# A change to a kernel

A Trainium2 kernel in Tile for eight cores. Each change is traced through the code before it is run; then its result is given, and at the end why.

## The inputs

From the reference program:

~~~python
kernel_name = 'mk_macaron_d1_jaxref_r8_2dfe1f'
_drawn_inputs = setup_float32
def setup_float32(seed: int=0):
    np.random.seed(seed)
    _w = jnp.asarray
    def _L0_attn_setup():
        import jax, jax.numpy as jnp
        import numpy as np
        HEADS = 16
        DIM_HEAD = 64
        SEG = 64
        THETA = 10000.0
        NEG_INF = -1e+30
        def _rotate_half(t):
            t2 = t.reshape(*t.shape[:-1], t.shape[-1] // 2, 2)
            return jnp.stack((-t2[..., 1], t2[..., 0]), axis=-1).reshape(t.shape)
        key = jax.random.key(0)
        ks = jax.random.split(key, 4)
        b, n, d = (2, 512, 128)
        dim_inner = HEADS * DIM_HEAD
        seq = jax.random.normal(ks[0], (b, n, d), dtype=jnp.float32)
        g_norm = jnp.ones((d,), dtype=jnp.float32)
        W_qkv = jax.random.normal(ks[1], (d, 3 * dim_inner), dtype=jnp.float32) * d ** (-0.5)
        W_out = jax.random.normal(ks[2], (dim_inner, d), dtype=jnp.float32) * dim_inner ** (-0.5)
        pm = jax.random.normal(ks[3], (2, HEADS, 16, DIM_HEAD), dtype=jnp.float32) * 0.02
        return {'seq': seq, 'g_norm': g_norm, 'W_qkv': W_qkv, 'W_out': W_out, 'pm': pm}
    _L0_attn_in = _L0_attn_setup()
    def _L0_ffn_setup():
        import jax, jax.numpy as jnp
        import numpy as np
        D_MODEL = 128
        N_EXPERTS = 8
        TOP_K = 2
        HIDDEN = 4 * D_MODEL
        key = jax.random.key(0)
        ks = jax.random.split(key, 6)
        B, S = (2, 256)
        x = jax.random.normal(ks[0], (B, S, D_MODEL), dtype=jnp.float32)
        shared_w1 = jax.random.normal(ks[1], (HIDDEN, D_MODEL), dtype=jnp.float32) * 0.02
        shared_w2 = jax.random.normal(ks[2], (D_MODEL, HIDDEN), dtype=jnp.float32) * 0.02
        experts_w1 = jax.random.normal(ks[3], (N_EXPERTS, HIDDEN, D_MODEL), dtype=jnp.float32) * 0.02
        experts_w2 = jax.random.normal(ks[4], (N_EXPERTS, D_MODEL, HIDDEN), dtype=jnp.float32) * 0.02
        gate_w = jax.random.normal(ks[5], (N_EXPERTS, D_MODEL), dtype=jnp.float32) * 0.02
        return {'x': x, 'shared_w1': shared_w1, 'shared_w2': shared_w2, 'experts_w1': experts_w1, 'experts_w2': experts_w2, 'gate_w': gate_w}
    _L0_ffn_in = _L0_ffn_setup()
    _d = {'L0_attn_seq': _L0_attn_in['seq'], 'L0_attn_g_norm': _L0_attn_in['g_norm'], 'L0_attn_W_qkv': _L0_attn_in['W_qkv'], 'L0_attn_W_out': _L0_attn_in['W_out'], 'L0_attn_pm': _L0_attn_in['pm'], 'L0_ffn_shared_w1': _L0_ffn_in['shared_w1'], 'L0_ffn_shared_w2': _L0_ffn_in['shared_w2'], 'L0_ffn_experts_w1': _L0_ffn_in['experts_w1'], 'L0_ffn_experts_w2': _L0_ffn_in['experts_w2'], 'L0_ffn_gate_w': _L0_ffn_in['gate_w']}
    _x0 = _d['L0_attn_seq']
    _d['L0_attn_seq'] = jax.random.normal(jax.random.fold_in(jax.random.key(0), 1), (8, 256, 128), dtype=_x0.dtype)
    del _x0
    return _d
def setup_float32(seed=0):
    import zlib
    import numpy as np
    out = dict(_drawn_inputs(seed))
    spreads = {'L0_attn_g_norm': (1.0, 0.2)}
    factors = {'L0_attn_pm': 31.897}
    for name, (base, spread) in spreads.items():
        noise = np.random.default_rng([zlib.crc32(name.encode()), seed]).standard_normal(out[name].shape)
        drawn = base * np.exp(spread * noise) if base else spread * noise
        out[name] = jnp.asarray(drawn.astype(out[name].dtype))
    for name, factor in factors.items():
        out[name] = (out[name] * factor).astype(out[name].dtype)
    return out
def setup_inputs():
    return {k: jnp.asarray(v).astype(jnp.bfloat16) for k, v in setup_float32(0).items()}
~~~

## The kernel

This version passes the check below.

~~~python
import numpy as np
import ml_dtypes
import concourse.bass as bass
import concourse.tile as tile
from concourse import mybir
BF = mybir.dt.bfloat16
F32 = mybir.dt.float32
AF = mybir.ActivationFunctionType
OP = mybir.AluOpType
AX = mybir.AxisListType
NEG = -1.0e30
BIG = 3.0e38
EPS_LN = 1e-5
EPS_RMS = float(np.finfo(np.float32).eps)
NWARM = 17
EPS_ATT = EPS_RMS * EPS_LN / (1.0 + EPS_RMS)
ALL = [list(range(8))]
def input_shard_spec():
    return {"L0_attn_seq": (("core_a", "core_b", "hbm"), None, None)}
def _consts():
    p = np.arange(128)
    c = p % 32
    t = np.arange(256)
    inv = 1.0 / (np.float32(10000.0) ** (np.arange(0, 64, 2, dtype=np.float32) / np.float32(64)))
    ang = t[None, :].astype(np.float32) * inv[c][:, None]
    cos, sin = np.cos(ang), np.sin(ang)
    i64 = np.arange(64)
    mask = np.where(i64[None, :] <= (p % 64)[:, None], 0.0, NEG)
    maskT = np.zeros((128, 64))
    maskT[64:] = np.where(i64[:, None] <= i64[None, :], 0.0, NEG)
    idd = np.concatenate([np.eye(64)] * 2)
    lsel = np.zeros((128, 4, 2, 64))
    psel = np.zeros((128, 2, 4, 16))
    dlt = np.zeros((128, 4))
    for seg in range(2):
        for h4 in range(4):
            for g in range(4):
                r = 16 * seg + h4 * 4 + g
                lsel[r, h4, seg] = -1.0
                psel[r, seg, h4] = -1.0
                dlt[r, g] = 1.0
    lsel[64:] = np.eye(64)[:, None, None, :]
    rt = np.zeros((128, 4, 64))
    rt[64:] = maskT[64:, None, :]
    hm = np.zeros((128, 8))
    sm = np.zeros((128, 2))
    for r in range(128):
        hm[r, r // 32] = 1.0
        hm[r, 4 + (r // 16) % 4] = 1.0
        sm[r, r // 64] = 1.0
    parts = [("ident", np.eye(128)), ("hm", hm), ("idd", idd), ("dlt", dlt), ("sm", sm), ("mask", mask), ("cos", cos), ("sin", sin),
             ("lsel", lsel.reshape(128, -1)), ("psel", psel.reshape(128, -1)), ("rt", rt.reshape(128, -1)), ("rt1", rt.reshape(128, -1))]
    off, o = {}, 0
    for n, a in parts:
        off[n] = (o, o + a.shape[1])
        o += a.shape[1]
    arr = np.concatenate([a for _, a in parts], axis=1).astype(ml_dtypes.bfloat16)
    return arr, off
def kernel(tc, ins, outs):
    nc = tc.nc
    with tc.tile_pool(name="w", bufs=1) as wp, tc.tile_pool(name="sb", bufs=1) as sb, \
            tc.tile_pool(name="wk", bufs=2) as wk:
        _body(nc, tc, ins, outs, wp, sb, wk)
def _body(nc, tc, ins, outs, wp, sb, wk):
    ps = {}
    def psum(h, y):
        if "cm" in ps:
            ps["cm"].__exit__(None, None, None)
            del ps["cm"]
        if h:
            ps["cm"] = tc.psum_pool(name=f"ps{h}", bufs=2, reuse_waits="tile")
            ps["p"], ps["h"], ps["y"] = ps["cm"].__enter__(), h, y
    def hps():
        return ps["p"].tile([128, 2, 512], F32, name="hps", tag="h", bufs=ps["h"])
    def yps(shape=(128, 512), dt=F32):
        return ps["p"].tile(list(shape), dt, name="yps", tag="y", bufs=ps["y"])
    arr, off = _consts()
    NA = off["hm"][1]
    cd = nc.inline_tensor(arr, name="kconst")
    xin = ins["L0_attn_seq"][0].rearrange("(c p) d -> p c d", p=128)
    xbf = sb.tile([128, 2, 128], BF, name="xbf")
    nc.sync.dma_start(out=xbf[:], in_=xin)
    warm = wp.tile([128, 256], BF, name="warm")
    nc.vector.memset(warm[:], 0.0)
    tiny = wp.tile([1, 8], F32, name="tiny")
    nc.scalar.activation(tiny[:, 0:1], warm[0:1, 0:1], AF.Silu)
    cst = wp.tile([128, arr.shape[1]], BF, name="cst")
    nc.scalar.dma_start(out=cst[:, 0:NA], in_=cd[:, 0:NA])
    def C(n, rows=slice(0, 128)):
        a, b = off[n]
        return cst[rows, a:b]
    ident = C("ident")
    gw = wp.tile([8, 128], BF, name="gw")
    nc.scalar.dma_start(out=gw[:], in_=ins["L0_ffn_gate_w"][:, :])
    pmk = wp.tile([16, 1024], BF, name="pmk")
    nc.scalar.dma_start(out=pmk[:].rearrange("p (h d) -> p h d", d=64), in_=ins["L0_attn_pm"][0].rearrange("h p d -> p h d"))
    s1n = wp.tile([128, 4, 128], BF, name="s1n")
    nc.scalar.dma_start(out=s1n[:], in_=ins["L0_ffn_shared_w1"].rearrange("(p c) d -> p c d", c=4))
    s2n = wp.tile([128, 512], BF, name="s2n")
    nc.scalar.dma_start(out=s2n[:], in_=ins["L0_ffn_shared_w2"][:, :])
    w1T, w2T = [], []
    w1d = ins["L0_ffn_experts_w1"].rearrange("e h d -> (e h) d")
    w2d = ins["L0_ffn_experts_w2"].rearrange("e d h -> (e d) h")
    gn = wp.tile([128, 1], BF, name="gn")
    pmv = wp.tile([128, 4, 64], BF, name="pmv")
    def pm_loads():
        for s in range(2):
            nc.gpsimd.dma_start(out=pmv[64 * s:64 * s + 64], in_=ins["L0_attn_pm"][1].rearrange("(g h) p d -> (h p) g d", h=4))
        nc.gpsimd.dma_start(out=gn[:], in_=ins["L0_attn_g_norm"].rearrange("(d o) -> d o", o=1))
    for lo, hi in ((0, 2), (2, 4), (4, 6), (6, 8)):
        n = hi - lo
        a = wp.tile([128, 1, 512 * n], BF, name=f"w1_{lo}")
        nc.sync.dma_start_transpose(out=a[:], in_=w1d[lo * 512:hi * 512, :])
        b = wp.tile([128, 4, 128 * n], BF, name=f"w2_{lo}")
        nc.sync.dma_start_transpose(out=b[:], in_=w2d[lo * 128:hi * 128, :])
        for r in range(n):
            w1T.append(lambda c, a=a, r=r: a[:, 0, r * 512 + c * 128: r * 512 + c * 128 + 128])
            w2T.append(lambda c, b=b, r=r: b[:, c, r * 128:(r + 1) * 128])
    sw1 = wp.tile([128, 4, 128], BF, name="sw1")
    sw2 = wp.tile([128, 4, 128], BF, name="sw2")
    w1T.append(lambda c: sw1[:, c, :])
    w2T.append(lambda c: sw2[:, c, :])
    wq = wp.tile([128, 3072], BF, name="wq")
    nc.sync.dma_start(out=wq[:, 0:2048], in_=ins["L0_attn_W_qkv"][:, 0:2048])
    nc.sync.dma_start(out=cst[:, NA:], in_=cd[:, NA:])
    nc.sync.dma_start(out=wq[:, 2048:3072], in_=ins["L0_attn_W_qkv"][:, 2048:3072])
    wo = wp.tile([128, 8, 128], BF, name="wo")
    nc.sync.dma_start(out=wo[:], in_=ins["L0_attn_W_out"].rearrange("(c p) d -> p c d", p=128))
    mhalf = wp.tile([128, 2], F32, name="mhalf")
    nc.gpsimd.memset(mhalf[:], -0.5)
    mv = wp.tile([128, 2, 8], F32, name="mv")
    nc.gpsimd.memset(mv[:], -BIG)
    lx = wp.tile([128, 2, 16], F32, name="lx")
    nc.gpsimd.memset(lx[:], -BIG)
    lsel, psel = C("lsel").rearrange("p (h j) -> p h j", j=128), C("psel")
    RT = [C(n).rearrange("p (g i) -> p g i", i=64) for n in ("rt", "rt1")]
    m2, vaug = [], []
    for T in range(2):
        c = wp.tile([128, 128], BF, name=f"m2_{T}")
        nc.gpsimd.memset(c[:], 0.0)
        m2.append(c)
        c = wp.tile([128, 16, 65], BF, name=f"vaug{T}")
        nc.gpsimd.memset(c[:, :, 64:65], 1.0)
        vaug.append(c)
    gwT = wp.tile([128, 8], BF, name="gwT")
    def ln_stats(xts, eps):
        n = len(xts)
        mvv = wk.tile([128, 2, 2], F32, name="bnag", tag="bnag")
        sts = []
        for xt in xts:
            st = wk.tile([128, 6], F32, name="bnst", tag="bnst")
            nc.vector.bn_stats(st[:], xt)
            sts.append(st)
        for i in range(n):
            nc.vector.bn_aggr(mvv[:, i], sts[i][:])
        rs = wk.tile([128, 2], F32, name="rs", tag="rs")
        nc.vector.tensor_scalar(mvv[:, 0:n, 1], mvv[:, 0:n, 1], scalar1=eps, scalar2=None, op0=OP.add)
        nc.gpsimd.tensor_tensor(rs[:, 0:n], mvv[:, 0:n, 1], mhalf[:, 0:n], OP.pow)
        return [(mvv[:, i], rs[:, i:i + 1]) for i in range(n)]
    def ln_xn(xt, mr):
        xn = wk.tile([128, 128], BF, name="xn", tag="xn")
        nc.vector.tensor_scalar(xn[:], xt, scalar1=mr[0][:, 0:1], scalar2=mr[1], op0=OP.subtract, op1=OP.mult)
        return xn
    def ln_tr(xn, big=False):
        if big:
            tp = hps()[:, 0, 0:64].bitcast(BF)
        else:
            tp = yps((128, 128), BF)[:]
        nc.tensor.transpose(tp, xn[:], ident)
        return tp
    def ln_evac(dst, tp, scale=None):
        if scale is None:
            nc.vector.tensor_copy(dst, tp)
        else:
            nc.vector.tensor_scalar(dst, tp, scalar1=scale, scalar2=None, op0=OP.mult)
    def gate_pe(xnTs):
        lp = yps()
        for i, x in enumerate(xnTs):
            nc.tensor.matmul(lp[:, i * 8:i * 8 + 8], x, gwT[:], start=True, stop=True, skip_group_check=True)
        return lp
    def gating(lp, Ts):
        n, t0 = len(Ts), Ts[0]
        L = lx[:, t0:t0 + n]
        nc.vector.tensor_copy(L[:, :, 0:8], lp[:, 0:8 * n].rearrange("p (n e) -> p n e", e=8))
        m8 = wk.tile([128, 2, 8], F32, name="m8", tag="m8")
        for i in range(n):
            nc.vector.max(m8[:, i], L[:, i, 0:8])
        nc.gpsimd.tensor_copy(mv[:, t0:t0 + n, 0:2], m8[:, 0:n, 0:2])
        d = wk.tile([128, 2], F32, name="gd", tag="gd")
        nc.gpsimd.tensor_tensor(d[:, 0:n], m8[:, 0:n, 0], m8[:, 0:n, 1], OP.subtract)
        w = wk.tile([128, 2, 8], F32, name="gw2", tag="gw2")
        for i in range(n):
            nc.gpsimd.tensor_scalar(w[:, i], L[:, i, 0:8], scalar1=m8[:, i, 0:1], scalar2=2.0, op0=OP.is_ge, op1=OP.mult)
        return L, m8, d, t0, n, w
    def gate_mid(a):
        L, m8, d, t0, n, w = a
        L2 = wk.tile([128, 2, 16], F32, name="L2", tag="L2")
        for i in range(n):
            nc.vector.match_replace(out=L2[:, i], in_to_replace=mv[:, t0 + i], in_values=L[:, i], imm_value=BIG)
        q = wk.tile([128, 2, 8], F32, name="gq", tag="gq")
        nc.gpsimd.tensor_scalar(q[:, 0:n], L2[:, 0:n, 0:8], scalar1=1.0e38, scalar2=0.25, op0=OP.is_ge, op1=OP.mult)
        return w, q, d, n
    def gate_th(a):
        w, q, d, n = a
        th = wk.tile([128, 2], F32, name="gp", tag="gp")
        nc.scalar.activation(th[:, 0:n], d[:, 0:n], AF.Tanh, scale=0.5)
        gt = wk.tile([128, 2, 8], F32, name="gt", tag="gt", bufs=3)
        for i in range(n):
            nc.gpsimd.tensor_scalar(gt[:, i], w[:, i], scalar1=-1.0, scalar2=th[:, i:i + 1], op0=OP.add, op1=OP.mult)
        nc.gpsimd.tensor_tensor(gt[:, 0:n], gt[:, 0:n], q[:, 0:n], OP.mult)
        nc.gpsimd.tensor_tensor(gt[:, 0:n], gt[:, 0:n], q[:, 0:n], OP.add)
        return gt
    GROUPS = [(0, 1), (2, 3), (8,), (4, 5), (6, 7)]
    def ffn_h(xnT, es):
        hp = hps()
        hv = hp[:].rearrange("p a (b t) -> p (a b) t", t=128)
        for k, e in enumerate(es):
            for c in range(4):
                nc.tensor.matmul(hv[:, k * 4 + c, :], w1T[e](c), xnT, start=True, stop=True)
        n = 4 * len(es)
        hs = wk.tile([128, 8, 128], BF, name="hs", tag="hs", bufs=4)
        nc.scalar.activation(hs[:, 0:n], hv[:, 0:n], AF.Silu)
        return hs
    def ffn_y(hs, es, gt, src, acc, last=None, defer=None):
        yp = yps()
        for k, e in enumerate(es):
            for c in range(4):
                nc.tensor.matmul(yp[:, k * 128:(k + 1) * 128], hs[:, k * 4 + c, :], w2T[e](c), start=(k == 0 and c == 0),
                                 stop=True, skip_group_check=True)
        def add():
            for k, e in enumerate(es):
                a = src if e == 0 else acc
                o = last if (last is not None and e == es[-1]) else acc
                nc.vector.scalar_tensor_tensor(o, yp[:, k * 128:(k + 1) * 128], 0.5 if e == 8 else gt[:, e:e + 1], a, op0=OP.mult, op1=OP.add)
        if defer is None:
            add()
        else:
            defer.append(add)
    hmf = wp.tile([128, 8], F32, name="hmf")
    gnf = wp.tile([128, 1], F32, name="gnf")
    pk = wp.tile([128, 4, 2, 16], BF, name="pk")
    pkb = wp.tile([128, 8, 4, 16], BF, name="pkb")
    pmvb = wp.tile([128, 4, 4, 65], BF, name="pmvb")
    QK = [wp.tile([128, 4, 4, 2, 80], BF, name=f"QK{T}") for T in range(2)]
    pkv = pk[:].rearrange("p g e k -> p (g e) k")
    def consts0():
        pps = yps()
        for g in range(4):
            for e in range(2):
                nc.tensor.matmul(pps[:, (g * 2 + e) * 16:(g * 2 + e) * 16 + 16], pmk[:, g * 256 + e: (g + 1) * 256: 2],
                                 C("ident", slice(0, 16))[:, 0:16], start=True, stop=True)
        nc.vector.tensor_copy(pk[:].rearrange("p a b c -> p (a b c)"), pps[:, 0:128])
        nc.vector.tensor_copy(hmf[:], C("hm"))
    def consts1():
        nc.vector.tensor_scalar(gnf[:], gn[:], scalar1=float((1.0 + EPS_RMS) ** -0.5), scalar2=None, op0=OP.mult)
        for T in range(2):
            for s in range(2):
                nc.gpsimd.tensor_copy(QK[T][:, :, 2:4, s, 64:80], pk[:])
        for k in range(4):
            nc.gpsimd.tensor_copy(pmvb[:, k, :, 64], hmf[:, 4:8])
    def consts2():
        for h in range(4):
            nc.vector.tensor_scalar(pkb[:, :, h, :], pkv, scalar1=hmf[:, h:h + 1], scalar2=None, op0=OP.mult)
    def consts3(x, eng):
        eng.tensor_scalar(pmvb[:, :, x, 0:64], pmv[:], scalar1=hmf[:, 4 + x:5 + x], scalar2=None, op0=OP.mult)
    every = [sb.tile([128, 8, 128], BF, name=f"every{T}") for T in range(2)]
    o = outs[0].rearrange("b (c p) d -> p c b d", p=128)
    x3 = [sb.tile([128, 128], F32, name=f"x3_{T}") for T in range(2)]
    xfT = [sb.tile([128, 128], BF, name=f"xfT_{T}") for T in range(2)]
    yo = [sb.tile([128, 128], BF, name=f"yo{T}") for T in range(2)]
    xaT = [sb.tile([128, 128], BF, name=f"xaT{T}") for T in range(2)]
    x2 = [sb.tile([128, 128], F32, name=f"x2_{T}") for T in range(2)]
    st8 = [dict() for _ in range(2)]
    def qk_pe(T, u, split=False):
        if split:
            hvs = [yps()[:].rearrange("p (b t) -> p b t", t=128) for _ in range(2)]
        else:
            hp = hps()
            hvs = [hp[:, k].rearrange("p (b t) -> p b t", t=128) for k in range(2)]
        qs = wk.tile([128, 8, 128], BF, name="qs", tag="qs", bufs=3)
        st8[T]["qs", u] = qs
        for w in range(2):
            ra = wk.tile([128, 8, 128], BF, name=f"r{w}", tag=f"r{w}")
            st8[T]["r", u, w] = ra
        for k in range(2):
            g = 2 * u + k
            for j, (base, e) in enumerate(((0, 0), (0, 1), (1024, 0), (1024, 1))):
                nc.tensor.matmul(hvs[k][:, j, :], wq[:, base + g * 256 + e: base + (g + 1) * 256: 2], xaT[T][:], start=True, stop=True)
            if split:
                nc.scalar.copy(qs[:, 4 * k:4 * k + 4], hvs[k])
        if not split:
            nc.scalar.copy(qs[:], hp[:].rearrange("p a (b t) -> p (a b) t", t=128))
    def rope_mul(T, u, w, eng=None, part=(0, 8)):
        a, b = part
        cs = C(("cos", "sin")[w])[:, T * 128:(T + 1) * 128].unsqueeze(1).to_broadcast([128, b - a, 128])
        (eng or nc.vector).tensor_tensor(st8[T]["r", u, w][:, a:b], st8[T]["qs", u][:, a:b], cs, OP.mult)
    def rope_add(T, u, w, eng):
        dst = QK[T][:, 2 * u:2 * u + 2].rearrange("p g j s k -> p (g j) s k")[:, :, :, 0:64]
        a, b = (st8[T]["r", u, i][:].rearrange("p j (s k) -> p j s k", k=64) for i in range(2))
        eng.tensor_tensor(dst[:, w::2], a[:, w::2], b[:, 1 - w::2], OP.add if w else OP.subtract)
    def v_pe(T):
        for n in range(2):
            yp = yps()
            nc.tensor.matmul(yp[:], xaT[T][:], wq[:, 2048 + n * 512: 2048 + (n + 1) * 512], start=True, stop=True)
            nc.scalar.copy(vaug[T][:, 8 * n:8 * n + 8, 0:64], yp[:].rearrange("p (b d) -> p b d", d=64))
    def hd(pair, h4):
        return pair[h4 // 2][:, h4 % 2]
    def s_mask(T):
        pr = [hps(), hps()]
        st8[T]["s"] = pr
        for h4 in range(4):
            Sv = hd(pr, h4)[:, 0:320].rearrange("p (g k) -> p g k", k=80)
            nc.tensor.matmul(Sv[:, :, 0:64], ident, C("mask").unsqueeze(1).to_broadcast([128, 4, 64]), start=True, stop=True, skip_group_check=True)
    def s_main(T, u):
        pr = st8[T]["s"]
        for g in (2 * u, 2 * u + 1):
            for e in range(2):
                for h4 in range(4):
                    r = slice(32 * h4, 32 * h4 + 32)
                    Sv = hd(pr, h4)[:, 0:320].rearrange("p (g k) -> p g k", k=80)
                    for s in range(2):
                        nc.tensor.matmul(Sv[s * 64:s * 64 + 64, g, :], QK[T][r, g, e, s, 0:64], QK[T][r, g, 2 + e, s, :],
                                         start=False, stop=True, skip_group_check=True, tile_position=(32 * h4, 64 * s))
    def s_max(T, i):
        if i == 0:
            st8[T]["m"] = wk.tile([128, 16], BF, name="m", tag="m")
        nc.vector.tensor_reduce(st8[T]["m"][:, 8 * i:8 * i + 8], st8[T]["s"][i][:, :, 0:320].rearrange("p a (g k) -> p a g k", k=80), AX.X, OP.max)
    def s_m2(T):
        nc.vector.tensor_tensor(m2[T][:, 0:32].rearrange("p (s k) -> p s k", k=16), st8[T]["m"][:].unsqueeze(1).to_broadcast([128, 2, 16]),
                                C("sm").unsqueeze(2).to_broadcast([128, 2, 16]), OP.mult)
    def m_t(T):
        mt = yps()
        nc.tensor.matmul(mt[:, 0:64], m2[T][:], C("idd"), start=True, stop=True)
        nc.vector.tensor_tensor(RT[T][0:32], mt[0:32, 0:64].unsqueeze(1).to_broadcast([32, 4, 64]),
                                C("dlt", slice(0, 32)).unsqueeze(2).to_broadcast([32, 4, 64]), OP.mult)
    def st_pk(T):
        avt = yps()
        st8[T]["ta"] = avt
        for g in range(4):
            for e in range(2):
                for s in range(2):
                    nc.tensor.matmul(avt[64 * s:64 * s + 64, g * 64:(g + 1) * 64], pkb[:, 2 * g + e].rearrange("p a b -> p (a b)"), QK[T][:, g, e, s, 0:64],
                                     start=(g == 0 and e == 0), stop=True, skip_group_check=True, tile_position=(0, 64 * s))
    def st_main(T, i):
        hp = hps()
        st8[T]["t", i] = hp
        for g in range(4):
            for e in range(2):
                for k in range(2):
                    r = slice(64 * i + 32 * k, 64 * i + 32 * k + 32)
                    for s in range(2):
                        nc.tensor.matmul(hp[s * 64:s * 64 + 64, k, g * 64:(g + 1) * 64], QK[T][r, g, 2 + e, s, 0:64], QK[T][r, g, e, s, 0:64],
                                         start=(g == 0 and e == 0), stop=True, skip_group_check=True, tile_position=(64 * i + 32 * k, 64 * s))
    def st_sub(T):
        nc.tensor.matmul(st8[T]["ta"][:, 0:256], psel, RT[T], start=False, stop=True, skip_group_check=True)
        for h4 in range(4):
            nc.tensor.matmul(st8[T]["t", h4 // 2][:, h4 % 2, 0:256], lsel[:, h4], RT[T], start=False, stop=True, skip_group_check=True)
    def exps(T):
        ex = wk.tile([128, 4, 256], BF, name="at", tag="at")
        apm = wk.tile([128, 256], BF, name="apm", tag="apm")
        nc.scalar.activation(apm[:], st8[T]["ta"][:, 0:256], AF.Exp, scale=0.125)
        for k in range(2):
            for i in range(2):
                nc.scalar.activation(ex[:, 2 * i:2 * i + 2, k * 128:k * 128 + 128], st8[T]["t", i][:, :, k * 128:k * 128 + 128], AF.Exp, scale=0.125)
        st8[T]["e"] = (ex, apm)
    def av_pe(T, i):
        ex, apm = st8[T]["e"]
        hp = hps()
        st8[T]["av", i] = hp
        for k in range(2):
            g = 2 * i + k
            for s in range(2):
                nc.tensor.matmul(hp[s * 64:s * 64 + 64, k, 0:260], apm[64 * s:64 * s + 64, g * 64:(g + 1) * 64],
                                 pmvb[64 * s:64 * s + 64, g].rearrange("p a b -> p (a b)"), start=True, stop=True,
                                 skip_group_check=True, tile_position=(64 * s, 64 * s))
        for k in range(2):
            g = 2 * i + k
            for h4 in range(4):
                for s in range(2):
                    nc.tensor.matmul(hp[s * 64:s * 64 + 64, k, h4 * 65:(h4 + 1) * 65], ex[s * 64:s * 64 + 64, h4, g * 64:(g + 1) * 64],
                                     vaug[T][s * 64:s * 64 + 64, 4 * g + h4, :], start=False, stop=True,
                                     skip_group_check=True, tile_position=(64 * s, 64 * s))
    def o_norm(T, gp):
        O = wk.tile([128, 8, 64], BF, name="O", tag="O", bufs=4)
        st8[T]["O", gp] = O
        v4 = st8[T]["av", gp][:, :, 0:260].rearrange("p a (h d) -> p a h d", d=65)
        rc = wk.tile([128, 2, 4], F32, name="rc", tag="rc")
        nc.vector.reciprocal(rc[:], v4[:, :, :, 64])
        nc.vector.tensor_tensor(O[:].rearrange("p (a h) d -> p a h d", h=4), v4[:, :, :, 0:64],
                                rc[:].unsqueeze(3).to_broadcast([128, 2, 4, 64]), OP.mult)
    def o_t(T, hf, eng=None):
        tp = yps((128, 4, 128), BF)
        ot = wk.tile([128, 4, 128], BF, name="ot", tag="ot", bufs=4)
        st8[T]["ot", hf] = ot
        Of = st8[T]["O", hf][:].rearrange("p g d -> p (g d)")
        for c in range(4):
            nc.tensor.transpose(tp[:, c, :], Of[:, c * 128:(c + 1) * 128], ident)
        if eng is None:
            nc.scalar.copy(ot[:], tp[:])
        else:
            eng.tensor_copy(ot[:], tp[:])
    def w_out(T):
        wps = yps()
        for c in range(8):
            nc.tensor.matmul(wps[:, 0:128], st8[T]["ot", c // 4][:, c % 4, :], wo[:, c, :], start=(c == 0), stop=(c == 7))
        st8[T]["wp"] = wps
    def fill(n, w=256, dst=None):
        st = dst is None
        if st:
            dst = yps()[:, 0:w]
        for _ in range(n):
            nc.tensor.matmul(dst, warm[:, 0:128], warm[:, 0:w], start=st, stop=True, skip_group_check=True)
    E = mybir.EngineType
    x1 = [sb.tile([128, 128], F32, name=f"x1_{T}") for T in range(2)]
    xnT = [sb.tile([128, 128], BF, name=f"xnT_{T}") for T in range(2)]
    with tc.manual_schedule(engines={E.PE, E.Activation, E.DVE, E.Pool}):
        psum(2, 4)
        fill(16)
        mr = [ln_stats([xbf[:, T, :]], EPS_LN)[0] for T in range(2)]
        pm_loads()
        hq = [[], []]
        dfr = []
        def y1(T, k, defer=False):
            ffn_y(*hq[T][k], gts[T], xbf[:, T, :], x1[T][:], defer=dfr if defer else None)
        def h1(T, k):
            hq[T].append((ffn_h(xnT[T][:], GROUPS[k]), GROUPS[k]))
        gps = yps()
        nc.tensor.matmul(gps[:, 0:8], gw[:, :], C("ident", slice(0, 8))[:, 0:8], start=True, stop=True)
        xn = ln_xn(xbf[:, 0, :], mr[0])
        tp = ln_tr(xn, True)
        nc.vector.tensor_copy(gwT[:], gps[:, 0:8])
        ln_evac(xnT[0][:], tp)
        fill(4, 128)
        xn = ln_xn(xbf[:, 1, :], mr[1])
        h1(0, 0)
        ln_evac(xnT[1][:], ln_tr(xn, True))
        consts0()
        lps = gate_pe([xnT[T][:] for T in range(2)])
        ga = gating(lps, [0, 1])
        h1(1, 0)
        swp = []
        for nat in (lambda c: s1n[:, c, :], lambda c: s2n[:, c::4]):
            tp = yps((128, 4, 128), BF)
            for c in range(4):
                nc.tensor.transpose(tp[:, c, :], nat(c), ident)
            swp.append(tp)
        nc.vector.tensor_copy(sw1[:], swp[0][:])
        ga = gate_mid(ga)
        gt = gate_th(ga)
        nc.vector.tensor_copy(sw2[:], swp[1][:])
        gts = [gt[:, T] for T in range(2)]
        h1(0, 1)
        h1(1, 1)
        y1(0, 0)
        y1(1, 0)
        h1(0, 2)
        y1(0, 1)
        h1(1, 2)
        y1(1, 1)
        consts1()
        consts3(0, nc.gpsimd)
        consts3(1, nc.gpsimd)
        h1(0, 3)
        y1(0, 2)
        h1(1, 3)
        y1(1, 2)
        consts2()
        y1(0, 3)
        h1(0, 4)
        y1(1, 3)
        consts3(3, nc.vector)
        h1(1, 4)
        y1(0, 4)
        mr0, = ln_stats([x1[0][:]], EPS_ATT)
        consts3(2, nc.gpsimd)
        nc.scalar.activation(tiny[:, 1:2], hq[1][4][0][0:1, 7, 0:1], AF.Exp)
        y1(1, 4)
        fill(4)
        xn0 = ln_xn(x1[0][:], mr0)
        tp0 = ln_tr(xn0)
        fill(3)
        ln_evac(xaT[0][:], tp0, gnf[:, 0:1])
        mr1, = ln_stats([x1[1][:]], EPS_ATT)
        psum(3, 2)
        qk_pe(0, 0, split=True)
        qk_pe(0, 1)
        s_mask(0)
        rope_mul(0, 0, 0, part=(0, 4))
        xn1 = ln_xn(x1[1][:], mr1)
        rope_mul(0, 0, 1, part=(0, 4))
        tp1 = ln_tr(xn1)
        rope_mul(0, 0, 0, part=(4, 8))
        rope_mul(0, 0, 1, part=(4, 8))
        rope_add(0, 0, 0, nc.gpsimd)
        ln_evac(xaT[1][:], tp1, gnf[:, 0:1])
        rope_add(0, 0, 1, nc.vector)
        fill(3, 192, dst=st8[0]["s"][0][:, 0, 320:512])
        qk_pe(1, 0)
        v_pe(0)
        rope_mul(0, 1, 0)
        rope_mul(0, 1, 1)
        rope_mul(1, 0, 1, eng=nc.gpsimd)
        rope_add(0, 1, 0, nc.vector)
        rope_add(0, 1, 1, nc.vector)
        s_main(0, 0)
        fill(3, 192, dst=st8[0]["s"][0][:, 0, 320:512])
        s_main(0, 1)
        st_pk(0)
        qk_pe(1, 1)
        rope_mul(1, 0, 0)
        rope_add(1, 0, 0, nc.gpsimd)
        rope_add(1, 0, 1, nc.gpsimd)
        s_max(0, 0)
        s_max(0, 1)
        s_m2(0)
        st_main(0, 0)
        m_t(0)
        st_main(0, 1)
        st_sub(0)
        exps(0)
        rope_mul(1, 1, 0)
        rope_mul(1, 1, 1)
        rope_add(1, 1, 1, nc.vector)
        rope_add(1, 1, 0, nc.vector)
        v_pe(1)
        av_pe(0, 0)
        o_norm(0, 0)
        av_pe(0, 1)
        o_norm(0, 1)
        s_mask(1)
        o_t(0, 0)
        s_main(1, 0)
        s_main(1, 1)
        o_t(0, 1)
        s_max(1, 0)
        s_max(1, 1)
        w_out(0)
        s_m2(1)
        nc.vector.tensor_tensor(x2[0][:], st8[0]["wp"][:, 0:128], x1[0][:], OP.add)
        st_main(1, 0)
        st_main(1, 1)
        fill(2, 256, dst=st8[1]["t", 1][:, 1, 256:512])
        m_t(1)
        st_pk(1)
        fill(3, 256, dst=st8[1]["t", 1][:, 1, 256:512])
        st_sub(1)
        fill(4)
        exps(1)
        nc.scalar.activation(tiny[:, 2:3], st8[1]["e"][0][0:1, 3, 255:256], AF.Silu)
        mr0, = ln_stats([x2[0][:]], EPS_LN)
        xn0 = ln_xn(x2[0][:], mr0)
        ccm = tc.collective(replica_groups=ALL, shared_outs=[every[0][:], every[1][:]], sems=2)
        cc = ccm.__enter__()
        hq = [[], []]
        def h2(T, k):
            hq[T].append((ffn_h(xfT[T][:], GROUPS[k]), GROUPS[k]))
        def y2(T, k):
            ffn_y(*hq[T][k], gts[T], x2[T][:], x3[T][:], last=yo[T][:] if k == 4 else None)
        tp0 = ln_tr(xn0)
        ln_evac(xfT[0][:], tp0)
        av_pe(1, 0)
        o_norm(1, 0)
        av_pe(1, 1)
        h2(0, 0)
        lp = gate_pe([xfT[0][:]])
        o_norm(1, 1)
        ga = gating(lp, [0])
        h2(0, 1)
        o_t(1, 0, nc.vector)
        h2(0, 2)
        o_t(1, 1, nc.vector)
        ga = gate_mid(ga)
        gts[0] = gate_th(ga)[:, 0]
        h2(0, 3)
        w_out(1)
        nc.vector.tensor_tensor(x2[1][:], st8[1]["wp"][:, 0:128], x1[1][:], OP.add)
        mr1, = ln_stats([x2[1][:]], EPS_LN)
        y2(0, 0)
        h2(0, 4)
        xn1 = ln_xn(x2[1][:], mr1)
        y2(0, 1)
        tp1 = ln_tr(xn1)
        ln_evac(xfT[1][:], tp1)
        y2(0, 2)
        h2(1, 0)
        lp = gate_pe([xfT[1][:]])
        ga = gating(lp, [1])
        h2(1, 1)
        y2(0, 3)
        ga = gate_mid(ga)
        gts[1] = gate_th(ga)[:, 0]
        y2(0, 4)
        inc0 = cc.remote_dma_broadcast_einops(every[0][:], yo[0][:], remote_sem=cc.sems[0], repeat="R p f -> S p R f")
        for k in range(2, 5):
            h2(1, k)
            y2(1, k - 2)
        y2(1, 3)
        y2(1, 4)
        inc1 = cc.remote_dma_broadcast_einops(every[1][:], yo[1][:], remote_sem=cc.sems[1], repeat="R p f -> S p R f")
        cc.wait_inc(cc.sems[0], inc0, acquire=[every[0][:]])
        nc.sync.dma_start(out=o[:, 0], in_=every[0][:])
        cc.wait_inc(cc.sems[1], inc1, acquire=[every[1][:]])
        nc.sync.dma_start(out=o[:, 1], in_=every[1][:])
        ccm.__exit__(None, None, None)
        psum(0, 0)
~~~

## The check

Each version is built for the chip and then run in the instruction-level simulator with its race detector on. The run must end, and the outputs must be finite and agree with the reference within bounds. A version can fail by a data race, a semaphore race, a deadlock, NaN or inf, wrong values, a read of memory that it has not written, or a refusal by the build. The simulator fills memory that was never written with NaN and refuses most reads of bytes that still belong to an earlier tile. Tile gives a tile its slot at its first write; tiles of one tag take their slots in the order in which the code first writes them, while other ready work may be reordered; a deadlock over slots is found when the kernel is built. The race detector takes semaphore waits and drains, with what follows from them, as order. Queue order serves between TensorE's matmuls and transposes, except in the row-tile case below; on another engine it does not order a compute instruction's write after an earlier compute instruction's read, whatever the distance. It also counts as data races, when nothing orders them, two engines on one PSUM bank and 32-partition quadrant, reads included; two matmuls from different row tiles of one tiling mode into one bank and quadrant; and two Pool instructions in which different Q7 cores both read or both write the same 16 partitions, the cores being counted from each operand's start partition. A wait on an engine's compute instruction covers its earlier compute instructions. Most reads of SBUF or PSUM bytes last written under another tensor's name are refused, padding included.

## Change 1, to the kernel above

~~~diff
--- before.py
+++ after.py
@@ -264,7 +264,7 @@
     def consts3(x, eng):
         eng.tensor_scalar(pmvb[:, :, x, 0:64], pmv[:], scalar1=hmf[:, 4 + x:5 + x], scalar2=None, op0=OP.mult)
     every = [sb.tile([128, 8, 128], BF, name=f"every{T}") for T in range(2)]
-    o = outs[0].rearrange("b (c p) d -> p c b d", p=128)
+    o = outs[0].rearrange("r (c a b) d -> c r a (b d)", c=2, a=16)
     x3 = [sb.tile([128, 128], F32, name=f"x3_{T}") for T in range(2)]
     xfT = [sb.tile([128, 128], BF, name=f"xfT_{T}") for T in range(2)]
     yo = [sb.tile([128, 128], BF, name=f"yo{T}") for T in range(2)]
@@ -590,16 +590,16 @@
         ga = gate_mid(ga)
         gts[1] = gate_th(ga)[:, 0]
         y2(0, 4)
-        inc0 = cc.remote_dma_broadcast_einops(every[0][:], yo[0][:], remote_sem=cc.sems[0], repeat="R p f -> S p R f")
+        inc0 = cc.remote_dma_broadcast_einops(every[0][:], yo[0][:], remote_sem=cc.sems[0], repeat="R (a b) f -> S (R a) b f", sizes=dict(a=16))
         for k in range(2, 5):
             h2(1, k)
             y2(1, k - 2)
         y2(1, 3)
         y2(1, 4)
-        inc1 = cc.remote_dma_broadcast_einops(every[1][:], yo[1][:], remote_sem=cc.sems[1], repeat="R p f -> S p R f")
+        inc1 = cc.remote_dma_broadcast_einops(every[1][:], yo[1][:], remote_sem=cc.sems[1], repeat="R (a b) f -> S (R a) b f", sizes=dict(a=16))
         cc.wait_inc(cc.sems[0], inc0, acquire=[every[0][:]])
-        nc.sync.dma_start(out=o[:, 0], in_=every[0][:])
+        nc.sync.dma_start(out=o[0], in_=every[0][:].rearrange("q b f -> q (b f)"))
         cc.wait_inc(cc.sems[1], inc1, acquire=[every[1][:]])
-        nc.sync.dma_start(out=o[:, 1], in_=every[1][:])
+        nc.sync.dma_start(out=o[1], in_=every[1][:].rearrange("q b f -> q (b f)"))
         ccm.__exit__(None, None, None)
         psum(0, 0)
~~~

### Trace

1. The diff, hunk by hunk.
 - `o` changes from a view `p c b d` of `outs[0]` to `"r (c a b) d -> c r a (b d)"` with c=2, a=16. Only the output view changes.
 - The two broadcasts change `repeat` from `"R p f -> S p R f"` to `"R (a b) f -> S (R a) b f"` with `sizes=dict(a=16)`. They touch `every[T]`, `yo[T]` and `cc.sems[T]`.
 - The two stores become `o[T]` from `every[T][:].rearrange("q b f -> q (b f)")`, on the sync queue.
 - No pool tag, PSUM bank or tile declaration changes.

2. Shapes of the output view. `outs[0]` is indexed `b (c p) d` with p=128 in the old line, and the store paired it with `every[T]` of [128, 8, 128], so it is [8, 256, 128]. In the new view c=2, a=16, so b = 256/32 = 8. `o` is [2, 8, 16, 1024]. The group `(b d)` is b stride 128, d stride 1, contiguous, so it merges. `o[0]` is [8, 16, 1024] with strides r: 32768, a: 1024, inner: 1.

3. Shapes of the store. `every[0][:]` is [128, 8, 128]; rearranged it is [128, 1024], contiguous per partition. Destination is [8, 16, 1024], source [128, 1024]. Does a DMA accept differing ranks? Element counts agree: 8·16·1024 = 131072 = 128·1024. The kernel already has a rank mismatch of another kind: `pmv[64*s:64*s+64]` is [64, 4, 64], while its source `"(g h) p d -> (h p) g d"` has h stride 1024 and p stride 64 over 16, which merges to 64 rows, so that one is equal rank and offers no support. Another candidate is `a = wp.tile([128, 1, 512 * n])` receiving a transpose of a 2-D source, but that is another instruction. The dimensions r and a do not merge (r stride 32768 against 16·1024 = 16384), so the author could not write `(r a)` as one stride. Whether the builder demands equal shapes or only equal element order is not shown by the printed lines.

4. Order in flat traversal. Source partition q = 16·r + a, then b·128 + d. Destination row r, then a, then (b d). If flat order pairs them, partition 16r+a goes to out[r, 128c + 8a + b, d]. The source keeps partitions in dim 0 alone, so the Trainium skill's rule in "DMA: Bandwidth & Descriptors" about non-leading dims stepping whole partitions is not broken: only the DRAM side has the split r, a.

5. The broadcast. Previously each core R's `yo` [p, f] went to partition p, slot R of `every` on all S receivers. Now `(a b)` with a=16 splits 128 source partitions to a=16, b=8; source partition 8a+b goes to destination partition 16R+a, column block b. Middle trip: R=3, p=77 gives a=9, b=5, so destination partition 57, bytes 5·256 to 6·256. Last: R=7, p=127 gives partition 127, b=7. The 8·16 rows cover all 128 partitions, each 8 blocks once. Values match step 4: out[3, 128c+72+5].

6. Is the source pattern legal? For the SBUF source, partitions are split into a, b: a steps 8 rows, b steps 1 row. The skill page warns that an SBUF-side DMA pattern whose later dim steps whole partitions mis-addresses. The einops helper receives `(a b)` in the source on dim 0; merged it stays one partition dim of 128 with step 1. The destination, though, is `(R a) b f`: for fixed R, 16 partitions, b, f. Traversed in the source order (a, b, f), the destination is a at partition step, b in-row step 128, f, so partition is dim 0 on that side. The source can be [128, 128] flat, a single partition dim, and the destination [16, 8, 128]; flat orders agree. So a legal lowering exists, and the helper's `sizes` argument shows it takes splits. Its body is left out.

7. Semaphores. `inc0` and `inc1` come from the helper, and each wait names the matching sem and value. If fewer engines serve a 16-row destination, the return value still feeds the wait. Each sem has one broadcast, so no shared fill arises. `acquire=[every[0][:]]` covers the whole tile, and all 128 partitions × 8 blocks are written by the eight cores, so nothing unwritten is read. The store follows the wait.

8. Transposes against remote writes: the `dma_start_transpose` loads feed w1T, w2T; h2 and y2 use every expert before the broadcasts on a core, as before. Peers' timing is unchanged in kind.

9. Weighing. Coverage, values and order agree. The remaining risk is a build refusal, by the store's rank mismatch or the helper's split. The riskiest new access is the broadcast into `(R a) b f`, closed by the bijection of step 5 and the flat agreement of step 6. The forecast is a pass, with refusal by the build as the alternative.

Verdict before the run: it passes the check (chance of passing: 70 in 100).

### Result

The version passed the check.

## Why change 1 passed

A near version read memory that it had not written, or went out of bounds:

~~~text
concourse.bass_interp.WorkerFailure: Worker process crashed during simulation: 1 (exit code 1), 2 (exit code 1), 3 (exit code 1), 5 (exit code 1), 6 (exit code 1), 7 (exit code 1), 8 (exit code 1)
Worker 1 raised ValueError: every0_167: access pattern [[16384, 8], [1, 16384]] at element offset 0, with 2-byte elements, spans bytes [0, 32768) of each partition, counted from the tensor's first byte there, but the tensor's bytes there are [0, 2048). On trn2 a run past the end does not wrap into the next partition: it lands on whatever is allocated after the tensor in the same one. Keep the access inside the tensor, or allocate one tensor that covers the whole range
[cut]
~~~

From that version to this one:

~~~diff
--- before.py
+++ after.py
@@ -599,7 +599,7 @@
         inc1 = cc.remote_dma_broadcast_einops(every[1][:], yo[1][:], remote_sem=cc.sems[1], repeat="R (a b) f -> S (R a) b f", sizes=dict(a=16))
         cc.wait_inc(cc.sems[0], inc0, acquire=[every[0][:]])
-        nc.sync.dma_start(out=o[0], in_=every[0][:].rearrange("(r a) b f -> r a (b f)", a=16))
+        nc.sync.dma_start(out=o[0], in_=every[0][:].rearrange("q b f -> q (b f)"))
         cc.wait_inc(cc.sems[1], inc1, acquire=[every[1][:]])
-        nc.sync.dma_start(out=o[1], in_=every[1][:].rearrange("(r a) b f -> r a (b f)", a=16))
+        nc.sync.dma_start(out=o[1], in_=every[1][:].rearrange("q b f -> q (b f)"))
         ccm.__exit__(None, None, None)
         psum(0, 0)
~~~

The easiest place to break was the SBUF side of the final store. `o[0]` is [8, 16, 1024] with r step 32768 and a step 1024, so r and a cannot merge in DRAM. Splitting the partitions of `every[0]` to match is tempting.

The near version did that with `every[0][:].rearrange("(r a) b f -> r a (b f)", a=16)`. One row of `every[0]` holds 8·128 = 1024 elements, 2048 bytes. The split left dim 0 stepping 16 rows, 16·1024 = 16384, and folded the sixteen rows into a later run of 16384 elements. The message prints exactly that: `[[16384, 8], [1, 16384]]`, 32768 bytes against 2048. The rule stands in the message, and the Trainium skill's DMA rules agree: partitions come from dim 0 only.

The passing line `every[0][:].rearrange("q b f -> q (b f)")` keeps 128 partitions in dim 0 and a 1024-element run within each row. Only the DRAM side keeps the split, and flat order pairs partition 16r+a with `o[c]` at [r, a].

That matches the broadcast `"R (a b) f -> S (R a) b f"`, which puts token 8a+b of core R at partition 16R+a, block b. `acquire=[every[0][:]]` makes the store wait for the count.

The trace in hindsight. The forecast was right. Steps 4 and 6 decided it: order agrees, and partitions stay in dim 0 on the SBUF side.

Step 3 is false in "already has a rank mismatch of another kind": the `pmv` load has [64, 4, 64] on both sides, as the same step then concedes.

Step 7 is false in "Each sem has one broadcast, so no shared fill arises": all eight senders add to every receiver's `cc.sems[T]`. The store is safe because the count that it waits for is the total over all the senders.

Step 3 left open whether the store may pair [128, 1024] with [8, 16, 1024]; the run settles that it may. Step 6 rested on the helper's left-out body; the run settles that `sizes=dict(a=16)` builds and gives the right values. Step 8 leaves a peer's early write beside this core's transposes unexamined, and a simulator pass does not settle that for the chip.

To carry over. When a store's DRAM view splits rows that sit on SBUF partitions, check that the SBUF operand keeps every partition in dim 0 and runs no further than its own row, then check that the flat orders of both sides agree.
